# A change to a kernel

A Trainium2 kernel in raw Bass. Each change is traced through the code before it is run; then its result is given, and at the end why.

## The inputs

From the reference program:

~~~python
kernel_name = 'mk_vit_tower_d1_tok_img256_r4_304ad4'
~~~

The reference program's inputs, by name, type and shape:

~~~text
x: float32 [4, 64, 64, 64]
L0_tok_conv1_w: float32 [16, 64]
L0_tok_conv1_b: float32 [16]
L0_tok_bn_gamma: float32 [16]
L0_tok_bn_beta: float32 [16]
L0_tok_bn_mean: float32 [16]
L0_tok_bn_var: float32 [16]
L0_tok_conv2_w: float32 [9, 16]
L0_tok_conv2_b: float32 [9]
L0_attn_Wq: float32 [64, 64]
L0_attn_bq: float32 [64]
L0_attn_Wk: float32 [64, 64]
L0_attn_bk: float32 [64]
L0_attn_Wv: float32 [64, 64]
L0_attn_bv: float32 [64]
L0_ffn_router_w: float32 [32, 64]
L0_ffn_router_b: float32 [32]
L0_ffn_W1: float32 [32, 64, 16]
L0_ffn_b1: float32 [32, 16]
L0_ffn_W2: float32 [32, 16, 64]
L0_ffn_b2: float32 [32, 64]
~~~

## The kernel

This version passes the check below. Parts that the changes do not touch are left out, as marked.

~~~python
import numpy as np
import concourse.bass as bass
from concourse import mybir
from contextlib import ExitStack
F32 = mybir.dt.float32
BF16 = mybir.dt.bfloat16
I32 = mybir.dt.int32
ALU = mybir.AluOpType
ACT = mybir.ActivationFunctionType
AX_X = mybir.AxisListType.X
ds = bass.ds
B, C, IMG, W = 4, 64, 64, 64
O, TAPS = 16, 9
D = W
HH = 2
TILES = IMG // HH
S = TILES * 128
QB = 1024
BT = QB // 128
NQ = S // QB
BLOCKS = B * NQ
PAIRS = TILES // 2
E, H = 32, 16
FT = E * H // 128
RING = 4
GRING = NQ + 1
HRING = NQ + 2
SCALE = float(D) ** -0.5
# ... lines 29 to 34 left out
GUARD_STEPS = 4
# ... lines 36 to 39 left out
def columns(parts):
    at, out = 0, {}
    for name, n in parts.items():
        out[name] = (at, at + n)
        at += n
# ... lines 45 to 60 stand in the diff
HALF = PAIRS // 2
def attention(n, g):
# ... lines 63 to 81 stand in the diff
        12: at(5, "cc"),
        13: at(5, "cv"),
# ... lines 84 to 124 left out
        self.of, self.nth, self.earlier, self.before_block = {}, {}, {}, []
        held, count = {}, [0] * PLACES
# ... lines 127 to 138 left out
def vit_block_kernel(nc, x, once, kept, out):
    filters = nc.dram_tensor("filters", (BLOCKS, HH, TAPS, BT * W), F32).ap()
    choices = nc.dram_tensor("choices", (BLOCKS, E, 2, 512), BF16).ap()
    plan = whole_plan()
    places = Places(plan)
    with ExitStack() as ctx:
        def sb(name, shape, dt=F32):
            return ctx.enter_context(nc.sbuf_tensor(name, shape, dt))
        def sem(name):
            return ctx.enter_context(nc.semaphore(name))
        xin = sb("xin", [128, 2, TILES + 2, W])
        hres = sb("hres", [128, HRING * BT, D])
        tap_product = sb("tap_product", [128, 2, BT, W])
        conv1 = sb("conv1", [128, 2, 512])
        conv1_first = sb("conv1_first", [128, 512])
        table_loaded = sb("table_loaded", [1, 1])
        filters_sb = sb("filters_sb", [128, 2, 512])
        filter_ring = sb("filter_ring", [128, SLOTS, CHUNK, BT * W])
# ... lines 157 to 159 left out
        probs = sb("probs", [128, RING, QB])
# ... lines 161 to 169 left out
        chosen = sb("chosen", [128, FT, 2, 512], BF16)
# ... lines 171 to 174 left out
        ones = sb("ones", [128, 128])
        ident_bf = sb("ident_bf", [128, 128], BF16)
# ... lines 177 to 185 stand in the diff
        w = sb("w", [128, KEPT_N])
        conv1_w = sb("conv1_w", [128, 64])
        conv2_w = sb("conv2_w", [128, 64])
        w1 = sb("w1", [128, E * H])
        mask_w = sb("mask_w", [128, E * H], BF16)
        router_w = sb("router_w", [128, E])
        b2_parts = sb("b2_parts", [128, 2, D], BF16)
# ... lines 193 to 195 left out
        wqk = sb("wqk", [64, 2, 128])
# ... lines 197 to 204 stand in the diff
        w2 = keep["w2"].rearrange("p (f d) -> p f d", f=FT)
# ... lines 206 to 239 stand in the diff
        diag_ready, shifted_ready, shifted_copied = sem("diag_ready"), sem("shifted_ready"), sem("shifted_copied")
# ... lines 241 to 253 stand in the diff
            return g_copied[i % GRING], 32 * ((i - NQ) // GRING + 1)
        def image_rows(b, half, lo, hi):
# ... lines 256 to 261 stand in the diff
        def _(sp):
            def load_image(b, lo, hi, loaded, halves=range(HH)):
                for half in halves:
                    sp.dma_start(*image_rows(b, half, lo, hi)).then_inc(loaded, 16)
            def store_block(m):
                fin = f"fin@{m}"
                sp.wait_ge(drained[places.of[fin]], places.nth[fin])
                for half in range(HH):
                    rows = out.rearrange("b (c h q t) w -> b q h c (t w)", c=C, h=HH, q=NQ)
                    sp.dma_start(rows[m // NQ, m % NQ, half, :, :],
# ... lines 272 to 283 stand in the diff
                for c in range(2):
                    sp.dma_start(choices[i, :, c, :], onehot_t[64 * c:64 * c + E, :]).then_inc(choices_stored, 16)
                sp.wait_ge(choices_stored, 32 * (i - CHOSEN_BY_DMA[0] + 1))
                for f in range(FT):
                    rows = choices[i, f * 128 // H:(f + 1) * 128 // H, :, :].rearrange("e c n -> e (c n)")
                    sp.dma_start(chosen[:, f, :, :].rearrange("p c n -> p (c n)"),
# ... lines 290 to 303 stand in the diff
                g = f"g@{i}"
                sp.wait_ge(drained[places.of[g]], places.nth[g])
                for c in range(2):
                    part = g_t[:, i % GRING, :, half_of(c)]
                    sp.dma_start(part[rows_of(1 - c)], part[rows_of(c)]).then_inc(g_copied[i % GRING], 16)
# ... lines 309 to 327 stand in the diff
            spread_filters(NQ + 1)
# ... lines 329 to 353 left out
        def _(pool):
# ... lines 355 to 360 left out
            pool.drain()
            P.engine_nop().then_inc(constants_ready, 1)
# ... lines 363 to 377 stand in the diff
            pool.drain()
            P.tensor_scalar(centred_qk[:, :, D], wqk[:, :, 0], 1.0 / BIAS_AT, None,
                            ALU.mult).then_inc(qk_weights_ready, 1)
            part = g_tile[0:64, :, 0:32]
# ... lines 382 to 388 left out
            pool.drain()
            P.tensor_scalar(centred_qk[:, :, 0], row_mean[:, :], -1.0 / D, None, ALU.mult)
            P.tensor_scalar(row_mean[:, :], row_mean[:, :], 1.0 / D, None, ALU.mult)
# ... lines 392 to 398 stand in the diff
            pool.drain()
            P.tensor_tensor(b2_rest[:, 0, :], keep["b2"][0:E, :], b2_bf[:, 0, :], ALU.subtract)
            pool.drain()
# ... lines 402 to 407 left out
            for r in range(2):
# ... lines 409 to 411 left out
                pool.drain()
                P.tensor_copy(b2_parts[64 * r:64 * r + E, 1, :], b2_bf[:, 2, :])
                pool.drain()
# ... lines 415 to 425 stand in the diff
                P.tensor_copy(mask_w[64 * r:64 * r + E, :], load["mask"][0:E])
                pool.drain()
            P.engine_nop().then_inc(pool_weights_ready, 1)
        @block.tensor
        def _(pe):
            T = nc.tensor
            def wait_free(fill):
                if places.earlier[fill]:
                    wait_drained(places.earlier[fill])
            def wait_drained(fill):
                pe.wait_ge(drained[places.of[fill]], places.nth[fill])
# ... lines 437 to 443 stand in the diff
                    pe.wait_ge(power_read, k)
# ... lines 445 to 453 left out
            def turn(tiles, ident=ident):
                for j in range(BT // 2):
                    for h in range(2):
                        for a in range(2):
                            last = T.matmul(both[rows_of(a), h, j * 64:(j + 1) * 64], tiles[2 * j + a][rows_of(h)],
                                            ident[rows_of(h), rows_of(h)], start=True, stop=True)
                return last
            def fill(full):
# ... lines 462 to 471 stand in the diff
                k = places.of[full]
                mine, done = place[k], filled[k]
                par, q = i // NQ % 2, i % NQ
# ... lines 475 to 487 stand in the diff
                        pe.wait_ge(conv_weights_ready, 1)
                    for b in sorted({k // NQ for k in blocks_with(i)}):
                        pe.wait_ge(x_loaded[b % 2], 32 * (b // 2 + 1))
                    for k in blocks_with(i):
                        for r in range(2):
                            c = r ^ (k - i)
                            last = T.matmul(both[rows_of(c), r, :], conv1_w[rows_of(r), :],
                                            xin[rows_of(r), k // NQ % 2, k % NQ * BT + 1:(k % NQ + 1) * BT + 1, :],
                                            start=True, stop=True)
# ... lines 497 to 502 stand in the diff
                            last = T.matmul(both[rows_of(b), r, :], conv2_w[rows_of(r), :], conv1[rows_of(r), b, :],
# ... lines 504 to 511 stand in the diff
                    else:
                        pe.wait_ge(xn_ready, i + 1)
                        src = keys[:, par, q * BT:(q + 1) * BT, :]
                    last = turn([src[:, t, :] for t in range(BT)])
# ... lines 516 to 522 stand in the diff
                            cols = slice(0, 512) if i < NQ else half_of(c)
                            last = T.matmul(both[rows_of(c), r, 0:cols.stop - cols.start],
# ... lines 525 to 589 left out
            def score(n, g, c):
                i, k = attention(n, g)
                for r in range(2):
                    for h in range(2):
                        last = T.matmul(scores[rows_of(h), c, r * 512:(r + 1) * 512],
                                        keys_t[rows_of(r), i // NQ % 2, k * 128 + 64 * h:k * 128 + 64 * h + 64],
                                        g_t[rows_of(r), i % GRING, c, :], start=True, stop=True)
                return last
            def into_z(n, g):
                i, k = attention(n, g)
                for r in range(2):
                    for h in range(2):
                        for c in range(2):
                            last = T.matmul(z_ps[rows_of(c), h, :], keys[rows_of(h), i // NQ % 2, 2 * k + r, :],
                                            probs[rows_of(h), (2 * g + c) % RING, r * 512:(r + 1) * 512],
                                            start=(begins(n, g) and r == 0), stop=(ends(n, g) and r == 1))
                return last
            def usual_score(n, g):
                for c in range(2):
                    unit = (n * PAIRS + g) * 2 + c
                    if unit > 1:
                        pe.wait_ge(probs_ready, unit - 1)
                    score(n, g, c).then_inc(scores_ready, 1)
            def usual_weigh(n, g):
                if begins(n, g) and (n or g):
                    if n < 2:
                        pe.wait_ge(z_kept, 2 * n + g // HALF)
                    else:
# ... lines 618 to 639 stand in the diff
                        pe.wait_ge(g_tile_ready, (r + 16 * b) * 2 + (u + 1))
# ... lines 641 to 656 left out
                                 start=False, stop=True).then_inc(shifted_ready, 1)
# ... lines 658 to 664 stand in the diff
                for q in range(NQ):
# ... lines 666 to 668 left out
            def shift_if_needed(b):
# ... lines 670 to 692 stand in the diff
                    if n < 2 and i == 0 and k % (PAIRS // NQ) == 0:
                        wait_drained(f"xt@{k // (PAIRS // NQ)}")
                    if k == 0:
                        wait_drained(f"g@{i}")
# ... lines 697 to 703 stand in the diff
                at_once = n < 2 and g == HALF
                if at_once:
                    usual_weigh(n, g - 1)
                for full in names:
# ... lines 708 to 736 stand in the diff
                    A.copy(z_part[:, 2 * n + g // HALF - 1, :, :], z_ps[:, :, :]).then_inc(z_kept, 1)
            def drain(full):
                name, i = split(full)
                if name.startswith("pow"):
# ... lines 741 to 743 left out
                    if k > GUARD_STEPS + 1:
                        A.copy(norm[:, :], z_ps[:, 0, k % 2 * DB:k % 2 * DB + 1]).then_inc(power_read, 1)
                        return
# ... lines 747 to 755 stand in the diff
                    A.copy(o2_sb[:, :], place[k][:, 0, :]).then_inc(lower_copied, 1)
# ... lines 757 to 761 left out
                mine, done = place[k], drained[k]
                turned = both[:, :, 0:BT // 2 * 64].rearrange("p h (j n) -> p h j n", n=64)
# ... lines 764 to 776 stand in the diff
                elif name == "xt":
                    A.copy(in_order(keys_t[:, i // NQ % 2, i % NQ * 512:(i % NQ + 1) * 512]), turned).then_inc(done, 1)
# ... lines 779 to 794 left out
            def exponentiate(n, g):
                for c in range(2):
                    unit = (n * PAIRS + g) * 2 + c
                    act.wait_ge(scores_ready, unit + 1)
# ... lines 799 to 813 stand in the diff
                        if t or u:
# ... lines 815 to 830 left out
                act.drain()
            def shift_if_needed(b):
# ... lines 833 to 879 stand in the diff
            MINE = ("tap", "pz", "o2", "fin")
            def settle():
                dve.drain()
            def wide(v, n):
                return v.unsqueeze(v.ndim).broadcast_to([*v.shape, n])
            def rsqrt(dst, v, half):
# ... lines 886 to 898 left out
                settle()
                V.scalar_tensor_tensor(dst, half, 9.0 / 16.0, dst, ALU.add, ALU.mult)
                settle()
            total, var, scratch, rstd = (stat[:, k, :] for k in range(4))
            def normalise(src):
                V.reduce_sum(total, src, AX_X)
                settle()
                V.scalar_tensor_tensor(centred[:, :, :], wide(total, D), -1.0 / D, src, ALU.mult, ALU.add)
                settle()
                V.tensor_tensor(squares[:, :, :], centred[:, :, :], centred[:, :, :], ALU.mult)
                settle()
                V.reduce_sum(total, squares[:, :, :], AX_X)
                settle()
                V.tensor_scalar(var, total, 1.0 / D, EPS, ALU.mult, ALU.add)
                settle()
# ... lines 914 to 925 stand in the diff
                best = stat[:, 5, :]
# ... lines 927 to 934 left out
                settle()
# ... lines 936 to 954 stand in the diff
                    V.tensor_tensor(z_part[:, 0, :, :], z_part[:, 0, :, :], z_part[:, 2, :, :], ALU.add)
# ... lines 956 to 969 left out
            def drain(full):
# ... lines 971 to 976 left out
                if name.startswith("sum"):
                    part = int(name[3:])
                    slot, before = slot_of(i, part)
                    settle()
                    if part == 0:
# ... lines 982 to 995 stand in the diff
                    dve.wait_ge(choices_loaded, 16 * FT * (i - CHOSEN_BY_DMA[0] + 1))
                    dve.wait_ge(filled[k], places.nth[full])
# ... lines 998 to 1008 left out
                mine, done = place[k], drained[k]
                if full == "tap0@0":
                    dve.wait_ge(x_first_loaded, 32)
# ... lines 1012 to 1020 stand in the diff
                    rows = h2[:, i % 2, :, :].rearrange("p (j a) w -> p a j w", a=2)
                    V.reciprocal(rs, sums[:, :, :, D])
                    settle()
                    for a in range(2):
# ... lines 1025 to 1030 stand in the diff
                    write_normalised(y_block).then_inc(y_ready, 1)
# ... lines 1032 to 1067 left out
            def shift_if_needed(b):
                dve.wait_ge(flag_ready, 1)
                if b == 0:
                    dve.wait_ge(pool_weights_ready, 1)
                with dve.If(dve.value_load(flag[0:1, 0:1], min_val=0, max_val=1)):
                    find_max(b)
                with dve.Else():
                    dve.sem_inc(max_scores_read, 4 * TILES)
                    dve.sem_inc(diag_ready, S // 512)
# ... lines 1077 to 1100 left out
        lo, hi = at[name]
# ... lines 1102 to 1127 left out
    w2c = np.zeros((4, HH, O, TAPS, HH, C), np.float32)
# ... lines 1129 to 1137 left out
    once = _pack(dict(w2c=w2c.reshape(128, -1), w1m=twice(w1m, 0), w1b=twice(w1s, 0),
                      mask=mask.reshape(E, E * H), rm=twice(rm, 0), rb=twice(rs, 0),
                      wvm=value_diag(vm, 1.0), wvb=value_diag(vs, 0.0),
                      wqm=twice(qm.T, 1), wqb=twice(qs.T, 1), wkm=twice(km.T, 1), wkb=twice(ks.T, 1)),
                 ONCE_AT, ONCE_N)
    w2 = a["L0_ffn_W2"].reshape(FT, 128, D).transpose(1, 0, 2)
    kept = _pack(dict(ident=np.eye(128, dtype=np.float32), w1c=w1c.reshape(128, 128), w2=w2,
                      b2=a["L0_ffn_b2"], desc=np.tile(np.arange(E, 0, -1, dtype=np.float32), (128, 1)),
                      bn=np.tile(bn, (8, 1)), b2c=np.tile(a["L0_tok_conv2_b"][order], (128, 1)), e0=e0),
                 KEPT_AT, KEPT_N)
# ... lines 1148 to 1154 left out
~~~

## The check

Each version is built for the chip and then run in the instruction-level simulator with its race detector on. The run must end, and the outputs must be finite and agree with the reference within bounds. A version can fail by a data race, a semaphore race, a deadlock, NaN or inf, wrong values, a read of memory that it has not written, or a refusal by the build. The simulator fills memory that was never written with NaN and refuses most reads of bytes that still belong to an earlier tile.

## Change 1, to the kernel above

~~~diff
--- before.py
+++ after.py
@@ -45,16 +45,17 @@
     return out, at
 ONCE_AT, ONCE_N = columns(ONCE)
 KEPT_AT, KEPT_N = columns(KEPT)
-NONE = ("sum", "ln", "pow", "aw", "z")
+NONE = ("sum", "ln", "pow", "z", "add", "ask")
 CHOSEN_BY_DMA = range(3, BLOCKS - 2)
-USUAL, FIRST_TAP, TAP_PLACES = 0, 1, 6
+USUAL, FIRST_TAP, TAP_PLACES = 0, 1, 4
 AT_THE_END = {f"{name}@{BLOCKS - 2}": k for name, k in (("hid0", 7), ("hid1", 8), ("hid2", 7), ("hid3", 8), ("o2", 9))}
 AT_THE_END |= {f"{name}@{BLOCKS - 1}": k for name, k in (("hid1", 7), ("hid2", 8), ("o2", 9))}
 PLACES = 10
-WARM_UP = 8
+WARM_UP, KEEP_WARM = 8, 14
 CHUNK = 3
 CHUNKS = TAPS // CHUNK
 SLOTS = 2
+SPARE = SLOTS
 PAIRED = range(1, BLOCKS, 2)
 def at(i, names):
     return [f"{n}@{i}" for n in names.split()] if 0 <= i < BLOCKS else []
@@ -63,19 +64,19 @@
     if n > 1:
         return n, g
     return g // HALF, n * HALF + g % HALF
-ASKED = PAIRS // NQ - 1
 def begins(n, g):
     return g == 0 or n < 2 and g == HALF
 def ends(n, g):
     return g == PAIRS - 1 or n < 2 and g == HALF - 1
 def opening_groups():
-    first = "tap0 tap1 tap2 tap3 tap4 tap5"
     return {
-        -1: [*at(0, "c1 " + first), *at(1, "cc cv"), *at(0, "tap6 tap7 tap8 pow0 aw pow1 pow2"), *at(3, "cc"),
-             *at(0, "pow3 pow4 pow5 pow6"), *at(3, "cv"), *at(0, "xt g")],
+        -1: [*at(0, "c1 tap0 tap1 tap2 tap3"), *at(1, "cc"), *at(0, "tap4 add0 tap5 add1 pow0 tap6 add2"), *at(1, "cv"),
+             *at(0, "tap7 add3 pow1 tap8 add4 pow2 aw add5 pow3 add6 pow4 add7 pow5 add8 pow6 ask xt g")],
         0: at(1, "sum0 sum1 sum2 ln"),
         3: at(1, "xt"),
         4: [*at(1, "g"), *at(2, "sum0 sum1 sum2 ln")],
+        5: at(3, "cc"),
+        6: at(3, "cv"),
         HALF: at(3, "sum0 sum1 sum2 ln"),
         10: at(2, "xt"),
         11: at(2, "g"),
@@ -177,9 +178,8 @@
         centred_qk = sb("centred_qk", [64, 2, DB])
         row_mean = sb("row_mean", [64, 2])
         power = sb("power", [DB, 2, DB])
-        first_scale = sb("first_scale", [128, 1])
         flag = sb("flag", [128, 1], I32)
-        norm, judged = sb("norm", [128, 1]), sb("judged", [128, 1])
+        norm = sb("norm", [128, 1])
         g_tile = sb("g_tile", [128, 2, 128])
         max4 = sb("max4", [128, 2, 4])
         neg_max = sb("neg_max", [128, TILES])
@@ -197,8 +197,13 @@
         a_w = sb("a_w", [128, 128])
         bn = sb("bn", [128, 8])
         centred, squares = tap_product[:, 0], tap_product[:, 1]
+        spare_slot = chosen[:, :, :, :].rearrange("p f c n -> p (f c n)").bitcast(F32)[:, 0:CHUNK * BT * W].rearrange(
+            "p (t n) -> p t n", t=CHUNK)
+        first_products = [probs[:, t // 2, t % 2 * 512:t % 2 * 512 + 512].rearrange("p (r w) -> p r w", w=W)
+                          for t in range(TAPS - 1)] + [squares]
         diag = hidden[:, 0, :, :].rearrange("p u (j n) -> p u j n", j=4)
         staged = hidden[:, :, :, :].rearrange("p f c n -> p (f c n)")[:, 0:ONCE_N]
+        tap_weights = staged[:, 0:3 * 128].rearrange("p (k c) -> p k c", k=3)
         load = {n: staged[:, a:z] for n, (a, z) in ONCE_AT.items()}
         keep = {n: w[:, a:z] for n, (a, z) in KEPT_AT.items()}
         ident = keep["ident"]
@@ -206,34 +211,35 @@
         scores = ctx.enter_context(nc.psum_tensor("scores", [128, 2, QB], F32))
         z_ps = ctx.enter_context(nc.psum_tensor("z_ps", [128, 2, 512], F32))
         both = ctx.enter_context(nc.psum_tensor("both", [128, 2, 512], F32))
+        first_h = z_ps[:, 1, :].rearrange("p (r w) -> p r w", w=W)
         score_banks = [scores[:, c, :].rearrange("p (u n) -> p u n", u=2) for c in range(2)]
         place = [both, *(score_banks[c][:, u, :] for c in range(2) for u in range(2)), z_ps[:, 0, :], z_ps[:, 1, :],
                  *score_banks, z_ps]
-        kept_loaded, once_loaded, once_rest_loaded = sem("kept_loaded"), sem("once_loaded"), sem("once_rest_loaded")
+        kept_loaded, once_rest_loaded = sem("kept_loaded"), sem("once_rest_loaded")
+        tap_weights_loaded, conv2_w_loaded, ident_loaded = sem("tap_weights_loaded"), sem("conv2_w_loaded"), sem("ident_loaded")
+        h_ready, h_kept = sem("h_ready"), sem("h_kept")
         kept_first_loaded, qk_loaded = sem("kept_first_loaded"), sem("qk_loaded")
         x_first_loaded = sem("x_first_loaded")
         x_loaded = [sem("x_loaded0"), sem("x_loaded1")]
-        qk_weights_ready, a_written, a_ready = sem("qk_weights_ready"), sem("a_written"), sem("a_ready")
+        qk_weights_ready = sem("qk_weights_ready")
         bn_ready, conv_weights_ready = sem("bn_ready"), sem("conv_weights_ready")
         ones_ready = sem("ones_ready")
         constants_ready, pool_weights_ready = sem("constants_ready"), sem("pool_weights_ready")
         filled = [sem(f"filled{k}") for k in range(PLACES)]
         drained = [sem(f"drained{k}") for k in range(PLACES)]
         scores_ready, probs_ready, pv_done = sem("scores_ready"), sem("probs_ready"), sem("pv_done")
-        scores_ready_again, probs_ready_again = sem("scores_ready_again"), sem("probs_ready_again")
-        pv_done_again = sem("pv_done_again")
         z_copied = sem("z_copied")
         z_kept = sem("z_kept")
-        filters_stored = sem("filters_stored")
-        filters_loaded = [sem(f"filters_loaded{k}") for k in range(SLOTS)]
-        filters_used = [sem(f"filters_used{k}") for k in range(SLOTS)]
+        first_filters_stored, filters_stored = sem("first_filters_stored"), sem("filters_stored")
+        filters_loaded = [sem(f"filters_loaded{k}") for k in range(SLOTS + 1)]
+        filters_used = [sem(f"filters_used{k}") for k in range(SLOTS + 1)]
         xn_ready, upper_hidden = sem("xn_ready"), sem("upper_hidden")
         lower_copied = sem("lower_copied")
         choices_stored, choices_loaded = sem("choices_stored"), sem("choices_loaded")
         y_ready, onehot_ready = sem("y_ready"), sem("onehot_ready")
         out_stored = [sem("out_stored0"), sem("out_stored1")]
         centred_ready, power_written, power_read = sem("centred_ready"), sem("power_written"), sem("power_read")
-        flag_ready, first_scale_ready = sem("flag_ready"), sem("first_scale_ready")
+        flag_ready = sem("flag_ready")
         g_tile_ready = sem("g_tile_ready")
         g_copied = [sem(f"g_copied{k}") for k in range(GRING)]
         max_scores_ready, max_scores_read = sem("max_scores_ready"), sem("max_scores_read")
@@ -241,13 +247,25 @@
         block = ctx.enter_context(nc.Block())
         def groups_of(n):
             return [(g, plan[n].get(g, [])) for g in range(-1, PAIRS + 1)]
+        def load_tap_weights(engine, quarter):
+            rows = slice(32 * quarter, 32 * quarter + 32)
+            mine = len(range(quarter, TAPS, 4))
+            taps = once[rows, 0:3 * 4 * 128].rearrange("p (k i c) -> p k i c", k=3, i=4)[:, 0:mine, quarter, :]
+            engine.dma_start(tap_weights[rows, 0:mine, :], taps).then_inc(tap_weights_loaded, 16)
+        asked = plan[0][-1].index("ask@0")
+        def behind_ask():
+            return [(g, names[asked + 1:] if g < 0 else names) for g, names in groups_of(0)]
         def blocks_with(i):
             return [k for k in (i, i + 1) if k < BLOCKS]
         def filters_stored_with(i):
-            return 16 * HH * min(i + i % 2, BLOCKS - 1)
+            return 16 * HH * (min(i + i % 2, BLOCKS - 1) - 1)
         def slot_of(i, part):
             nth = (i - 1) * CHUNKS + part
-            return nth % SLOTS, nth // SLOTS
+            if nth <= SPARE:
+                return nth, 0
+            return (nth - 1) % SLOTS, (nth - 1) // SLOTS
+        def slot_rows(slot):
+            return spare_slot if slot == SPARE else filter_ring[:, slot, :, :]
         def half_of(c):
             return slice(256 * c, 256 * c + 256)
         def g_copies(i):
@@ -256,6 +274,14 @@
             r0, r1 = max(lo, 1 - half), min(hi, TILES + 2 - half)
             i0 = half * TILES + r0 - 1
             return xin[half * C:(half + 1) * C, b % 2, r0:r1, :], x[b, :, i0:i0 + r1 - r0, :]
+        def tap_shift(t):
+            return divmod([4, 0, 1, 2, 3, 5, 6, 7, 8][t], 3)
+        def tap_columns(t):
+            dw = tap_shift(t)[1]
+            return max(0, 1 - dw), min(W, W + 1 - dw)
+        def residual(i):
+            slot = i % HRING
+            return hres[:, slot * BT:(slot + 1) * BT, :]
         def rows_of(r):
             return slice(64 * r, 64 * r + 64)
         @block.sync
@@ -272,12 +298,14 @@
                                  out_sb[half * C:(half + 1) * C, m % 2, :, :].rearrange("c t w -> c (t w)")
                                  ).then_inc(out_stored[m % 2], 16)
             def store_filters(i):
+                for k in blocks_with(i):
+                    store_filters_of(i, k)
+            def store_filters_of(i, k):
                 cv = f"cv@{i}"
                 sp.wait_ge(drained[places.of[cv]], places.nth[cv])
-                for k in blocks_with(i):
-                    for half in range(HH):
-                        sp.dma_start(filters[k, half, :, :], filters_sb[half * 64:half * 64 + TAPS, half ^ (k - i), :]
-                                     ).then_inc(filters_stored, 16)
+                for half in range(HH):
+                    sp.dma_start(filters[k, half, :, :], filters_sb[half * 64:half * 64 + TAPS, half ^ (k - i), :]
+                                 ).then_inc(first_filters_stored if k == 1 else filters_stored, 16)
             def spread_choices(i):
                 ot = f"ot@{i}"
                 sp.wait_ge(drained[places.of[ot]], places.nth[ot])
@@ -290,14 +318,17 @@
                                  rows.unsqueeze(1).broadcast_to([128 // H, H, 2 * 512])
                                  ).then_inc(choices_loaded, 16)
             def spread_filters(i, parts=range(CHUNKS)):
-                sp.wait_ge(filters_stored, filters_stored_with(i))
+                if i == 1:
+                    sp.wait_ge(first_filters_stored, 16 * HH)
+                else:
+                    sp.wait_ge(filters_stored, filters_stored_with(i))
                 for part in parts:
                     slot, before = slot_of(i, part)
                     if before:
                         sp.wait_ge(filters_used[slot], before)
                     for half in range(HH):
                         rows = filters[i, half, part * CHUNK:(part + 1) * CHUNK, :]
-                        sp.dma_start(filter_ring[half * C:(half + 1) * C, slot, :, :],
+                        sp.dma_start(slot_rows(slot)[half * C:(half + 1) * C],
                                      rows.unsqueeze(0).broadcast_to([C, CHUNK, BT * W])
                                      ).then_inc(filters_loaded[slot], 16)
             def copy_queries(i):
@@ -309,19 +340,24 @@
             def load_next_image(n):
                 sp.wait_ge(xn_ready, NQ * (n // NQ + 1))
                 load_image(n // NQ + 2, 0, TILES + 2, x_loaded[n // NQ % 2])
-            first, taps, rest_of_it = KEPT_AT["b2c"][1], ONCE_AT["w2c"][1], ONCE_AT["wkb"][1]
+            first, ident_end = KEPT_AT["b2c"][1], KEPT_AT["ident"][1]
+            taps, rest_of_it = ONCE_AT["w2c"][1], ONCE_AT["wkb"][1]
             sp.dma_start(w[:, 0:first], kept[:, 0:first]).then_inc(kept_first_loaded, 16)
             load_image(0, 0, BT + 2, x_first_loaded, [0])
-            sp.dma_start(staged[:, 0:taps], once[:, 0:taps]).then_inc(once_loaded, 16)
+            load_tap_weights(sp, 0)
+            load_tap_weights(sp, 2)
             sp.dma_start(staged[0:D, taps:rest_of_it], once[0:D, taps:rest_of_it]).then_inc(qk_loaded, 16)
+            sp.dma_start(w[:, first:ident_end], kept[:, first:ident_end]).then_inc(ident_loaded, 16)
             load_image(0, BT + 2, TILES + 2, x_loaded[0])
-            sp.dma_start(w[:, first:], kept[:, first:]).then_inc(kept_loaded, 16)
+            sp.dma_start(w[:, ident_end:], kept[:, ident_end:]).then_inc(kept_loaded, 16)
+            store_filters_of(1, 1)
+            spread_filters(1)
+            store_filters_of(1, 2)
             load_image(1, 0, TILES + 2, x_loaded[1])
             sp.dma_start(staged[:, rest_of_it:], once[:, rest_of_it:]).then_inc(once_rest_loaded, 16)
-            store_filters(1)
+            spread_filters(2)
             store_filters(3)
-            for i in range(1, NQ):
-                spread_filters(i)
+            spread_filters(3)
             spread_filters(NQ)
             load_next_image(1)
             store_filters(NQ + 1)
@@ -363,15 +399,8 @@
             pool.wait_ge(kept_first_loaded, 16)
             for r in range(2):
                 P.tensor_copy(conv1_w[rows_of(r), 0:O], keep["w1c"][rows_of(r), r * O:(r + 1) * O])
-            pool.wait_ge(once_loaded, 16)
-            for r in range(2):
-                P.tensor_copy(conv2_w[64 * r:64 * r + O, 0:TAPS],
-                              load["w2c"][64 * r:64 * r + O].rearrange("p (t c) -> p t c", c=128)[:, :, 0])
             pool.drain()
             P.engine_nop().then_inc(conv_weights_ready, 1)
-            P.memset(mask_w[:, :], 0.0)
-            P.memset(b2_parts[:, :, :], 0.0)
-            pool.drain()
             pool.wait_ge(qk_loaded, 16)
             P.tensor_tensor(wqk[:, 0, :], load["wqm"][0:64], load["wqb"][0:64], ALU.subtract)
             P.tensor_tensor(wqk[:, 1, :], load["wkm"][0:64], load["wkb"][0:64], ALU.subtract)
@@ -392,7 +421,12 @@
             pool.drain()
             P.tensor_tensor(centred_qk[:, :, 1:D], wqk[:, :, 1:D], row_mean[:, :].unsqueeze(2).broadcast_to([64, 2, D - 1]),
                             ALU.subtract).then_inc(centred_ready, 1)
+            pool.wait_ge(power_read, GUARD_STEPS + 3)
+            P.tensor_scalar(flag[:, :], norm[:, :], 1.0, 0.0, ALU.is_le, ALU.is_equal).then_inc(flag_ready, 1)
+            P.memset(mask_w[:, :], 0.0)
+            P.memset(b2_parts[:, :, :], 0.0)
             pool.wait_ge(kept_loaded, 16)
+            pool.wait_ge(ident_loaded, 16)
             P.tensor_copy(ident_bf[:, :], ident)
             pool.drain()
             P.tensor_copy(b2_bf[:, 0, :], keep["b2"][0:E, :])
@@ -415,11 +449,6 @@
             pool.wait_ge(once_rest_loaded, 16)
             P.tensor_tensor(wv_w[:, :], load["wvm"], load["wvb"], ALU.subtract)
             P.tensor_tensor(router_w[:, :], load["rm"], load["rb"], ALU.subtract)
-            pool.wait_ge(power_read, GUARD_STEPS + 3)
-            P.tensor_scalar(judged[:, :], norm[:, :], 1.0, None, ALU.is_le)
-            pool.drain()
-            P.tensor_scalar(first_scale[:, :], judged[:, :], SCALE, None, ALU.mult).then_inc(first_scale_ready, 1)
-            P.tensor_scalar(flag[:, :], judged[:, :], -1.0, 1.0, ALU.mult, ALU.add).then_inc(flag_ready, 1)
             pool.wait_ge(xn_ready, 2)
             P.tensor_tensor(w1[:, :], load["w1m"], load["w1b"], ALU.subtract)
             for r in range(2):
@@ -437,7 +466,6 @@
             def power_step(k):
                 if k == 0:
                     pe.wait_ge(centred_ready, 1)
-                    wait_drained("tap4@0")
                     T.matmul(z_ps[0:DB, 0, 0:DB], centred_qk[:, 0, :], centred_qk[:, 1, :], start=True,
                              stop=True).then_inc(power_written, 1)
                 else:
@@ -462,10 +490,17 @@
                 name, i = split(full)
                 if name.startswith("pow"):
                     power_step(int(name[3:]))
-                elif name == "aw":
-                    wait_drained("tap5@0")
-                    T.matmul(z_ps[:, 1, 0:128], wqk[:, 0, :], wqk[:, 1, :], start=True,
-                             stop=True).then_inc(a_written, 1)
+                elif name.startswith("add"):
+                    t = int(name[3:])
+                    if t == 0:
+                        pe.wait_ge(ident_loaded, 16)
+                    wait_drained(f"tap{t}@0")
+                    lo, hi = tap_columns(t)
+                    for r in range(2):
+                        last = T.matmul(first_h[rows_of(r), :, lo:hi], ident[rows_of(r), rows_of(r)],
+                                        first_products[t][rows_of(r), :, lo:hi], start=(t == 0), stop=(t == TAPS - 1))
+                    if t == TAPS - 1:
+                        last.then_inc(h_ready, 1)
                 if name.startswith(NONE):
                     return
                 wait_free(full)
@@ -475,13 +510,15 @@
                 if name == "c1":
                     pe.wait_ge(x_first_loaded, 32)
                     T.matmul(mine[:, 0, :], keep["w1c"], xin[:, 0, 1:BT + 1, :], start=True, stop=True).then_inc(done, 1)
+                elif name == "aw":
+                    T.matmul(mine[:, 0, 0:128], wqk[:, 0, :], wqk[:, 1, :], start=True, stop=True).then_inc(done, 1)
                 elif name.startswith("tap"):
                     t = int(name[3:])
                     if t == 0:
-                        pe.wait_ge(once_loaded, 16)
+                        pe.wait_ge(tap_weights_loaded, 16 * 4)
                         wait_drained("c1@0")
                     rows = slice(32 * (t % 4), 32 * (t % 4) + 32)
-                    T.matmul(mine, load["w2c"][rows, t * 128:(t + 1) * 128], conv1_first[rows, :], start=True,
+                    T.matmul(mine, tap_weights[rows, t // 4, :], conv1_first[rows, :], start=True,
                              stop=True).then_inc(done, 1)
                 elif name == "cc":
                     if i == 1:
@@ -497,6 +534,8 @@
                     last.then_inc(done, 1)
                 elif name == "cv":
                     wait_drained(f"cc@{i}")
+                    if i == 1:
+                        pe.wait_ge(conv2_w_loaded, 32)
                     for k in blocks_with(i):
                         for r in range(2):
                             b = r ^ (k - i)
@@ -504,8 +543,6 @@
                                             start=True, stop=True)
                     last.then_inc(done, 1)
                 elif name in ("xt", "yt"):
-                    if full == "xt@0":
-                        pe.wait_ge(kept_loaded, 16)
                     if name == "yt":
                         pe.wait_ge(y_ready, i + 1)
                         src = y_block[:, :, :]
@@ -516,7 +553,7 @@
                     last.then_inc(done, 1)
                 elif name == "g":
                     if full == "g@0":
-                        pe.wait_ge(a_ready, 1)
+                        wait_drained("aw@0")
                     wait_drained(f"xt@{i}")
                     for r in range(2):
                         for c in range(2):
@@ -618,22 +655,6 @@
                         pe.wait_ge(z_copied, n)
                 pe.wait_ge(probs_ready, (n * PAIRS + g) * 2 + 2)
                 into_z(n, g).then_inc(pv_done, 1)
-            def attend_again():
-                into_z(0, HALF - 1)
-                for g in range(ASKED + 1):
-                    for c in range(2):
-                        if g or c:
-                            pe.wait_ge(probs_ready_again, max(1, 2 * g + c - 1))
-                        score(0, g, c).then_inc(scores_ready_again, 1)
-                    if g:
-                        pe.wait_ge(probs_ready_again, 2 * g)
-                        into_z(0, g - 1).then_inc(pv_done_again, 1)
-                pe.wait_ge(probs_ready_again, 2 * ASKED + 2)
-                into_z(0, ASKED).then_inc(pv_done_again, 1)
-                for g in range(ASKED + 1, PAIRS):
-                    usual_score(0, g)
-                    if g > ASKED + 1:
-                        usual_weigh(0, g - 1)
             def find_max(b):
                 def tile(r):
                     for u in range(2):
@@ -658,7 +679,10 @@
                 for k, count in enumerate(places.before_block[max(1, NQ * b)]):
                     if count:
                         pe.wait_ge(drained[k], count)
-                pe.wait_ge(probs_ready, max(2 * PAIRS * NQ * b, 2 * ASKED + 2))
+                if b:
+                    pe.wait_ge(probs_ready, 2 * PAIRS * NQ * b)
+                else:
+                    pe.wait_ge(kept_loaded, 16)
                 tile(0)
                 with pe.Fori(1, TILES // 2) as r:
                     tile(r)
@@ -670,23 +694,19 @@
                 pe.wait_ge(flag_ready, 1)
                 with pe.If(pe.value_load(flag[0:1, 0:1], min_val=0, max_val=1)):
                     if b == 0:
-                        usual_weigh(0, ASKED)
-                        for g, names in groups_of(0):
-                            if g >= ASKED:
-                                for full in names:
-                                    fill(full)
+                        for _, names in behind_ask():
+                            for full in names:
+                                fill(full)
                     find_max(b)
                     if b == 0:
-                        attend_again()
+                        for g, _ in behind_ask():
+                            group(0, g, [])
                 with pe.Else():
                     pe.sem_inc(max_scores_ready, 4 * TILES)
                     pe.sem_inc(shifted_ready, S // 512)
                     if b == 0:
-                        for full in plan[0][ASKED]:
-                            fill(full)
-                        for g, names in groups_of(0):
-                            if g > ASKED:
-                                group(0, g, names)
+                        for g, names in behind_ask():
+                            group(0, g, names)
             def group(n, g, names):
                 if n < BLOCKS and 0 <= g < PAIRS:
                     i, k = attention(n, g)
@@ -697,7 +717,7 @@
                         if i >= NQ:
                             pe.wait_ge(*g_copies(i))
                     if n == 0 and g == 0:
-                        pe.wait_ge(flag_ready, 1)
+                        pe.wait_ge(h_kept, 1)
                     usual_score(n, g)
                 if g == 0 and n:
                     usual_weigh(n - 1, PAIRS - 1)
@@ -708,29 +728,31 @@
                     fill(full)
                 if n < BLOCKS and 0 < g < PAIRS and not at_once:
                     usual_weigh(n, g - 1)
+            def warm(count, where):
+                for _ in range(count):
+                    T.matmul(where, ones[:, :], ones[:, :], start=True, stop=True)
             pe.wait_ge(ones_ready, 1)
-            for _ in range(WARM_UP):
-                T.matmul(both[:, 0, 0:128], ones[:, :], ones[:, :], start=True, stop=True)
+            warm(WARM_UP, both[:, 0, 0:128])
             pe.wait_ge(kept_first_loaded, 16)
-            for n in range(BLOCKS + 1):
+            for full in plan[0][-1][:asked]:
+                fill(full)
+            warm(KEEP_WARM, both[:, 1, 0:128])
+            shift_if_needed(0)
+            pe.wait_ge(pool_weights_ready, 1)
+            for n in range(1, BLOCKS + 1):
                 b = n // NQ
-                if n % NQ == 0 and 0 < b < B:
+                if n % NQ == 0 and b < B:
                     wait_drained(f"xt@{n + NQ - 1}")
                     wait_drained(f"g@{n + NQ - 1}")
                     for k in range(n, n + NQ):
                         pe.wait_ge(*g_copies(k))
                     shift_if_needed(b)
                 for g, names in groups_of(n):
-                    if n or g < ASKED:
-                        group(n, g, names)
-                if n == 0:
-                    group(0, ASKED, [])
-                    shift_if_needed(0)
-                    pe.wait_ge(pool_weights_ready, 1)
+                    group(n, g, names)
         @block.scalar
         def _(act):
             A = nc.scalar
-            MINE = ("c1", "cc", "cv", "xt", "yt", "g", "lg", "ot", "hid")
+            MINE = ("aw", "c1", "cc", "cv", "xt", "yt", "g", "lg", "ot", "hid")
             def keep_part(n, g):
                 if begins(n, g) and 0 < n * PAIRS + g < 2 * PAIRS:
                     act.wait_ge(pv_done, n * PAIRS + g)
@@ -747,9 +769,9 @@
                     A.activation(power[:, k % 2, 0:cols], z_ps[0:DB, 0, k % 2 * DB:k % 2 * DB + cols],
                                  ACT.Square if k == GUARD_STEPS else ACT.Copy,
                                  scale=1.0 if k else 1.0 / SAFE_VALUE).then_inc(power_read, 1)
-                elif name == "aw":
-                    act.wait_ge(a_written, 1)
-                    A.copy(a_w[:, :], z_ps[:, 1, 0:128]).then_inc(a_ready, 1)
+                elif full == f"add{TAPS - 1}@0":
+                    act.wait_ge(h_ready, 1)
+                    A.copy(residual(0), first_h).then_inc(h_kept, 1)
                 if name == "o2" and i >= BLOCKS - 2:
                     k = places.of[full]
                     act.wait_ge(filled[k], places.nth[full])
@@ -764,13 +786,17 @@
                 def in_order(cols):
                     return cols.rearrange("p (j h n) -> p h j n", h=2, n=64)
                 act.wait_ge(filled[k], places.nth[full])
-                if name == "c1":
+                if name == "aw":
+                    A.copy(a_w[:, :], mine[:, 0, 0:128]).then_inc(done, 1)
+                elif name == "c1":
                     A.activation(conv1_first[:, :], mine[:, 0, :], ACT.Relu, bias=bn[:, 1:2],
                                  scale=bn[:, 0:1]).then_inc(done, 1)
                 elif name == "cc":
                     A.activation(conv1[:, :, :], both[:, :, :], ACT.Relu, bias=bn[:, 1:2],
                                  scale=bn[:, 0:1]).then_inc(done, 1)
                 elif name == "cv":
+                    if i == NQ - 1:
+                        act.wait_ge(first_filters_stored, 16 * HH)
                     if i > 1:
                         act.wait_ge(filters_stored, filters_stored_with(i - 1))
                     A.copy(filters_sb[:, :, :], both[:, :, :]).then_inc(done, 1)
@@ -799,15 +825,8 @@
                     if unit >= RING:
                         act.wait_ge(pv_done, (unit - RING) // 2 + 1)
                     A.activation(probs[:, unit % RING, :], scores[:, c, :], ACT.Exp,
-                                 scale=first_scale[:, 0:1] if n == 0 and g <= ASKED else SCALE).then_inc(probs_ready, 1)
+                                 scale=SCALE).then_inc(probs_ready, 1)
                 keep_part(n, g)
-            def exponentiate_again(g, c):
-                unit = 2 * g + c
-                act.wait_ge(scores_ready_again, unit + 1)
-                if unit >= RING:
-                    act.wait_ge(pv_done_again, (unit - RING) // 2 + 1)
-                A.activation(probs[:, unit % RING, :], scores[:, c, :], ACT.Exp,
-                             scale=SCALE).then_inc(probs_ready_again, 1)
             def find_max(b):
                 def tile(r, t):
                     for u in range(2):
@@ -833,47 +852,42 @@
                 act.wait_ge(flag_ready, 1)
                 with act.If(act.value_load(flag[0:1, 0:1], min_val=0, max_val=1)):
                     if b == 0:
-                        for g, names in groups_of(0):
-                            if g >= ASKED:
-                                for full in names:
-                                    drain(full)
+                        for _, names in behind_ask():
+                            for full in names:
+                                drain(full)
                     find_max(b)
                     if b == 0:
-                        for g in range(ASKED + 1):
-                            for c in range(2):
-                                exponentiate_again(g, c)
-                        act.wait_ge(pv_done_again, ASKED + 1)
-                        for g in range(ASKED + 1, PAIRS):
-                            exponentiate(0, g)
+                        for g, _ in behind_ask():
+                            group(0, g, [])
                 with act.Else():
                     act.sem_inc(g_tile_ready, TILES)
                     act.sem_inc(shifted_copied, S // 512)
                     if b == 0:
-                        for full in plan[0][ASKED]:
-                            drain(full)
-                        for g, names in groups_of(0):
-                            if g > ASKED:
-                                group(0, g, names)
+                        for g, names in behind_ask():
+                            group(0, g, names)
             def group(n, g, names):
                 if n < BLOCKS and 0 <= g < PAIRS:
-                    if n == 0 and g == 0:
-                        act.wait_ge(first_scale_ready, 1)
                     exponentiate(n, g)
                 for full in names:
                     drain(full)
             act.dma_start(*image_rows(0, 1, 0, BT + 2)).then_inc(x_first_loaded, 16)
+            load_tap_weights(act, 1)
+            load_tap_weights(act, 3)
             act.wait_ge(constants_ready, 1)
+            for r in range(2):
+                rows = slice(64 * r, 64 * r + O)
+                act.dma_start(conv2_w[rows, 0:TAPS], once[rows, 0:TAPS * 128].rearrange("p (t c) -> p t c", c=128)[:, :, 0],
+                              allow_slow_non_contiguous=True).then_inc(conv2_w_loaded, 16)
             A.activation(table_loaded[:, :], ones[0:1, 0:1], ACT.Relu)
             act.wait_ge(bn_ready, 1)
-            for n in range(BLOCKS + 1):
-                if n % NQ == 0 and 0 < n // NQ < B:
+            for full in plan[0][-1][:asked]:
+                drain(full)
+            shift_if_needed(0)
+            for n in range(1, BLOCKS + 1):
+                if n % NQ == 0 and n // NQ < B:
                     shift_if_needed(n // NQ)
                 for g, names in groups_of(n):
-                    if n or g < ASKED:
-                        group(n, g, names)
-                if n == 0:
-                    group(0, ASKED, [])
-                    shift_if_needed(0)
+                    group(n, g, names)
         @block.vector
         def _(dve):
             V = nc.vector
@@ -914,12 +928,9 @@
                 rsqrt(rstd, var, scratch)
             def write_normalised(dst):
                 return V.tensor_tensor(dst[:, :, 1:D], centred[:, :, 1:D], wide(rstd, D - 1), ALU.mult)
-            def residual(i):
-                slot = i % HRING
-                return hres[:, slot * BT:(slot + 1) * BT, :]
-            def layernorm(i):
-                settle()
-                normalise(residual(i))
+            def layernorm(i, src):
+                settle()
+                normalise(src)
                 write_normalised(keys[:, i // NQ % 2, i % NQ * BT:(i % NQ + 1) * BT, :]).then_inc(xn_ready, 1)
             def first_best(i):
                 dve.wait_ge(drained[places.of[f"lg@{i}"]], places.nth[f"lg@{i}"])
@@ -936,19 +947,23 @@
                 for u in range(2):
                     last = V.tensor_tensor(onehot[:, :, u, :], pick[:, :, :], wide(best, E), ALU.is_equal)
                 last.then_inc(onehot_ready, 1)
-            def tap(i, t, source, sources_free):
-                mine, par, q = residual(i), i // NQ % 2, i % NQ
-                dh, dw = divmod([4, 0, 1, 2, 3, 5, 6, 7, 8][t], 3)
-                lo, hi = max(0, 1 - dw), min(W, W + 1 - dw)
+            def product(i, t, source, dst):
+                par, q = i // NQ % 2, i % NQ
+                dh, dw = tap_shift(t)
+                lo, hi = tap_columns(t)
                 flt = source.rearrange("p (r w) -> p r w", w=W)[:, :, lo:hi]
                 pix = xin[:, par, q * BT + dh:(q + 1) * BT + dh, lo + dw - 1:hi + dw - 1]
-                dst = mine if t == 0 else tap_product[:, t % 2, :, lo:hi]
-                product = V.scalar_tensor_tensor(dst, flt, keep["b2c"][:, t:t + 1], pix, ALU.add, ALU.mult)
+                return V.scalar_tensor_tensor(dst[:, :, lo:hi], flt, keep["b2c"][:, t:t + 1], pix, ALU.add, ALU.mult)
+            def tap(i, t, source, sources_free):
+                mine = residual(i)
+                lo, hi = tap_columns(t)
+                dst = mine if t == 0 else tap_product[:, t % 2]
+                last = product(i, t, source, dst)
                 if sources_free is not None:
-                    product.then_inc(sources_free, 1)
+                    last.then_inc(sources_free, 1)
                 settle()
                 if t:
-                    V.tensor_tensor(mine[:, :, lo:hi], mine[:, :, lo:hi], dst, ALU.add)
+                    V.tensor_tensor(mine[:, :, lo:hi], mine[:, :, lo:hi], dst[:, :, lo:hi], ALU.add)
             def whole_z(i):
                 if i == 0:
                     dve.wait_ge(z_kept, 3)
@@ -982,14 +997,18 @@
                         dve.wait_ge(x_loaded[i // NQ % 2], 32 * (i // NQ // 2 + 1))
                     dve.wait_ge(filters_loaded[slot], 32 * (before + 1))
                     for t in range(CHUNK):
-                        tap(i, part * CHUNK + t, filter_ring[:, slot, t, :],
+                        tap(i, part * CHUNK + t, slot_rows(slot)[:, t, :],
                             filters_used[slot] if t == CHUNK - 1 else None)
                     return
                 if name == "lg":
                     first_best(i)
                     return
                 if name == "ln":
-                    layernorm(i)
+                    layernorm(i, residual(i))
+                    return
+                if full == f"add{TAPS - 1}@0":
+                    dve.wait_ge(h_ready, 1)
+                    layernorm(0, first_h)
                     return
                 if name.startswith("hid") and i in CHOSEN_BY_DMA:
                     f, k = int(name[3:]), places.of[full]
@@ -1012,9 +1031,7 @@
                 dve.wait_ge(filled[k], places.nth[full])
                 if name.startswith("tap"):
                     t = int(name[3:])
-                    tap(i, t, mine, done)
-                    if t == TAPS - 1:
-                        layernorm(i)
+                    product(i, t, mine, first_products[t]).then_inc(done, 1)
                 elif name == "pz":
                     sums = both[:, :, 0:BT // 2 * 65].rearrange("p a (j w) -> p a j w", w=65)
                     rs = stat[:, 4, :].rearrange("p (a j) -> p a j", a=2)
@@ -1025,6 +1042,8 @@
                         last = V.tensor_tensor(rows[:, a], sums[:, a, :, 0:D], wide(rs[:, a], D), ALU.mult)
                     last.then_inc(done, 1)
                     settle()
+                    if i == 0:
+                        dve.wait_ge(h_kept, 1)
                     V.tensor_tensor(h2[:, i % 2, :, :], h2[:, i % 2, :, :], residual(i), ALU.add)
                     settle()
                     normalise(h2[:, i % 2, :, :])
~~~

### Trace

1. Hunks, in order.
 - Constants: `NONE` loses "aw", gains "add", "ask"; `TAP_PLACES` 6→4; `KEEP_WARM`, `SPARE = 2`.
 - Opening plan: `add0..add8` and `ask` in group -1; cc@3/cv@3 move to groups 5/6.
 - Buffers: `first_scale` and `judged` go; aliases `spare_slot` (in `chosen`), `first_products` (in `probs` and `squares`), `tap_weights` (in `staged`), `first_h` (PSUM bank `z_ps[:,1]`).
 - Semaphores: new tap, conv2, ident, h and first-filter ones; `*_again`, `a_*`, `first_scale_ready` go; a third filter slot.
 - Helpers: `load_tap_weights`, `behind_ask`, `slot_of`, `tap_shift`.
 - SP: split stores and loads. Pool: no conv2_w copies, flag earlier, memsets later.
 - PE: add matmuls, aw as a placed fill, the shift decision before any score. ACT: aw drain, `h_kept`, conv2_w DMAs.
 - DVE: products instead of tap sums; `layernorm(0, first_h)`.

2. Plan bookkeeping. TAP_PLACES 4 puts nine taps on places 1..4, the score half-banks; tap4 reuses tap0's place through `wait_free`. The body of `Places` is left out. `z_ps` is thus free of taps, which accounts for the removed `wait_drained("tap4@0")` and `wait_drained("tap5@0")`. "ask" is never filled: PE and ACT run `[:asked]` and then `asked+1:`. "aw" leaves `NONE` and joins ACT's `MINE`; `mine[:, 0, 0:128]` suits a three-dimensional place such as `both`.

3. Tap weights. The view column is (4k+i)*128, so quarter j holds taps j, j+4, j+8; counts are 3, 2, 2, 2. The matmul uses `tap_weights[rows, t // 4, :]` with rows 32*(t%4): t=0 gives k=0 quarter 0, t=5 k=1 quarter 1, t=8 k=2 quarter 0. The four DMAs give 64 and PE waits `16 * 4`. Columns 0..383 of `staged` lie below `taps` = 1152, clear of the q/k load.

4. conv2_w. ACT waits `constants_ready`, then two DMAs write rows 64r..64r+15, columns 0..8; PE waits 32 before cv@1. The source picks `[:, :, 0]` of the same rows as the removed Pool copy. Any memset before `constants_ready` is in left-out lines; the drain and `engine_nop` increment follow them.

5. Sum on PE. tap_shift(0)=(1,1), so columns are 0..64 and `start=True` covers the whole bank; r=0 writes partitions 0..63 and r=1 64..127. Does r=1's start clear r=0's bits? The Trainium skill's PSUM page says the clear covers only the quadrants written, so no. Later taps with dw=0 or 2 write 63 columns (504 elements) where bits are set and therefore add. Could two row tiles collide in this bank? That page measures errors for one bank × quadrant; these outputs are in disjoint quadrants. Pow products use bank `z_ps[:,0]`, so their starts do not reach this one.

6. Operands of the sum. `first_products` 0..7 occupy `probs` slots 0..3, halves 0 and 1; number 8 is `squares`. Each product writes exactly `lo:hi`, and the matmul reads exactly that after `wait_drained(f"tap{t}@0")`. `ident` is awaited by `ident_loaded` at t=0. Where ident lies in KEPT is in left-out lines; the two slices cover everything after `first` in any case. `probs` is first overwritten by Exp after `scores_ready` from a later matmul; matmuls complete in order, so the reads are over. `squares` is overwritten by DVE only after `h_ready`.

7. Readers of `first_h`. ACT: `act.wait_ge(h_ready, 1)`, then `A.copy(residual(0), first_h)`. DVE: `dve.wait_ge(h_ready, 1)`, then `normalise(first_h)`, whose reduce_sum and scalar_tensor_tensor read the same bank. Are these ordered? Nothing orders them; both start at h_ready. Neither writes it, so no stale byte results and a data race in the usual sense is absent. The skill's PSUM page, however, counts two engines reading one bank × quadrant as a collision on silicon. Whether the simulator flags read against read is not shown by any printed line. This remains an open risk.

8. Rewriting `first_h`. The next bank-1 write is `into_z` after scores. PE waits `h_kept` at n=0, g=0, which ends ACT's read. xt@0 waits `xn_ready` 1, signalled after DVE's reads and settles, and precedes the scores in both arms. `residual(0)` is read at pz@0 after `dve.wait_ge(h_kept, 1)`. layernorm's scalar_tensor_tensor has `wide(total)` in SBUF and one PSUM input, which is legal.

9. Filter ring. nth 0,1,2 → slots 0,1,2, before 0. nth 3→(0,1), 4→(1,1), 5→(0,2), 6→(1,2), 8→(1,3). Each count equals earlier uses of the slot. SPARE needs 1536 fp32 = 6144 bytes; `chosen` has 4096 bf16 = 8192 bytes. Its next printed write is `spread_choices(3)`, behind drained ot@3, far downstream of DVE's sum2@1.

10. Filter stores. k=1 gives `first_filters_stored` 32. i=2 waits 32*(2-1)=32: k=2. i=3 waits 96: k=2,3,4. i=15 waits 32*14=448: k=2..15. ACT before cv@3 waits 32 on each semaphore, so both stores from cv@1 are finished before `filters_sb` is overwritten. store(3) is issued after cv@3 drains, so no later increment can satisfy the wait for 32.

11. Can SP stall in a cycle? It waits for cv@1, whose image, bn, conv weights and conv2_w come from earlier SP entries, Pool, ACT and DVE. Image 1 and once_rest then go out before `spread_filters(2)`. nth 5 waits for two uses of slot 0: sums of nth 0 and 3, both already loaded. `store_filters(3)` waits for group 6; groups 0..6 need xt@1, whose sums came from `spread_filters(1)`. sums@3 are at group 8 and follow. No cycle.

12. Flag. `(norm <= 1) == 0` gives 0 for a safe norm and 1 otherwise, NaN included, as before. Pool waits power_read 7 (pow0..pow6), and PE issues all of these before `shift_if_needed(0)`. The memsets of mask_w and b2_parts are followed by drains before partial writes. DVE's call site of `shift_if_needed(0)` is left out; its `pool_weights_ready` needs xn_ready 2, which requires ln@1 on DVE first.

13. Removed waits. xt@0's `kept_loaded` becomes ident_loaded at add0. Pool still waits both kept loads before `pool_weights_ready`, and PE awaits that before n=1. g@0 waits drained aw@0 in place of a_ready. aw's operands are covered by pow0's centred_ready.

14. Warm-up. KEEP_WARM writes `both[:,1,0:128]`, and ACT reads `both[:,0]` for aw: different banks.

15. Branch arms. Taken arm: fills everything, find_max, then groups 0..15 with empty names; `usual_weigh` still runs at g==HALF through `at_once`, and ACT's group still calls `keep_part`. Other arm: normal groups. Each signals every unit once, so probs and pv counts match n=1.

16. Weighing. Every new count, alias and lifetime closes. The riskiest access is `first_h`: its overwrite is closed by `pe.wait_ge(h_kept, 1)` and xn_ready. The concurrent ACT and DVE reads in step 7 are the remaining hazard, of silicon kind, with no value change implied by ordering. A pass is forecast, with a bank conflict as the main alternative.

Verdict before the run: it passes the check (chance of passing: 66 in 100).

### Result

The version failed with a data race.

~~~text
PsumBankConflict: PSUM bank conflict (core 0): DVE READ(z_ps) and the earlier Activation READ(z_ps) both use PSUM bank 5, partitions 0-31, and nothing orders them: the earlier instruction is Activation instruction #17 and engine DVE is only synchronized with Activation instructions through #15.
Prior Instruction I-9331 : ACT TensorCopy wait:S[h_ready]>=1 out=[dt.float32@hres_set:[[3072, 128], [1, 512]]] in=[dt.float32@z_ps_set+512:[[1024, 128], [1, 512]]]  update:S[h_kept]++1
Current Instruction I-11695 : DVE TensorReduce out=[dt.float32@stat_set:[[64, 128], [1, 8]]] in=[dt.float32@z_ps_set+512:[[1024, 128], [64, 8], [1, 64]]] op=AluOpType.add axis=AxisListType.X 
~~~

## Trying a fix

Step 7 found this fault: in bank 5, `first_h`, ACT's I-9331 and DVE's I-11695 both start at `h_ready`, and DVE knows Activation only through #15, not #17. The repair must order the reads; `h_kept`, which I-9331 already increments, does it.

~~~diff
--- before.py
+++ after.py
@@ -1009,4 +1009,5 @@
                 if full == f"add{TAPS - 1}@0":
                     dve.wait_ge(h_ready, 1)
+                    dve.wait_ge(h_kept, 1)
                     layernorm(0, first_h)
                     return
~~~

`h_kept` rises when ACT's copy completes, so both DVE reads of `first_h` follow it. PE writes the bank again only behind `xn_ready`, which still follows those reads. ACT reaches the copy through earlier drains that need no later DVE work, so no cycle appears. The count stays 1 and no space is added. The remaining risk is a second fault that stood behind this early stop, in the new filter slots, the branch arms or left-out lines. Chance of passing: 80 in 100.

The patched version passed the check.

The run confirms that the added wait on `h_kept` orders the two reads, and no second fault shows; the patched version was not run on a chip. It cures the fault and gives up only the overlap of ACT's copy with DVE's first reads of `first_h`. The wait on `h_ready` beside it, and the later one on `h_kept` at pz@0, now add no order. The pass needed no other change.

## Why change 1 failed

The rule that decides the case is in the Trainium skill's PSUM page: two different engines must be kept apart on one bank and 32-partition quadrant, reads against reads included. A shared wait on the producer does not do that.

Before the change DVE built the sum in `residual(0)`, in SBUF, and alone read the tap filters, the outputs of the tap matmuls, from PSUM, so the layernorm had no PSUM operand to share.

A chip is exposed too: the page reports `PSUM_COLLISION` for ScalarE-read with VectorE-read, with mostly wrong data. Whether the two reads would overlap in this kernel on a chip was not tested.

The trace in hindsight. Step 7 found the pair and then mis-rated it. It says "a data race in the usual sense is absent" and leaves the checker's view as "an open risk", and step 16 discounts the hazard because it has "no value change implied by ordering". The result counts a PSUM bank conflict as a data race, and the PSUM page says colliding readers mostly get wrong data, so neither statement supports a pass. The two waits on `h_ready`, with nothing between the readers, together with the page's rule, made the bank conflict the likelier forecast before the run.

Step 2 is also loose where it calls places 1..4 "the score half-banks": each is 512 fp32 of a partition, a whole 2 KiB bank. This has no part in the failure.

Step 10 is right: before cv@3 ACT waits `16 * HH` = 32 on `first_filters_stored`, for k=1, and `filters_stored_with(2)` = `16 * HH * (2 - 1)` = 32 on `filters_stored`, for k=2. Step 8's order, reads before PE's rewrite, is sound, and the patched version keeps it. It orders PE against each reader and never one reader against the other.

To carry over. When a change lets a second engine read or write a PSUM bank in a quadrant that another engine uses, look for an order between the two accesses, by a semaphore directly or through a chain of waits. A shared wait on the producer does not order two readers, and on trn2 even a read-read overlap in one bank and quadrant is a collision.
